# A change to a kernel

A Trainium2 kernel in raw Bass. Each change is traced through the code before it is run; then its result is given, and at the end why.

## The inputs

The reference program's inputs, by name, type and shape:

~~~text
x: float32 [12500, 64]
src: int32 [212500]
dst: int32 [212500]
edge_attr_64: float32 [212500, 64]
L0_gnn_W: float32 [64, 128]
L0_gnn_attn_l: float32 [2, 64]
L0_gnn_attn_r: float32 [2, 64]
L0_gnn_bn_gamma: float32 [64]
L0_gnn_bn_beta: float32 [64]
L1_gnn_W1: float32 [64, 64]
L1_gnn_a1s: float32 [64]
L1_gnn_a1d: float32 [64]
L1_gnn_b1: float32 [64]
L1_gnn_W2: float32 [64, 64]
L1_gnn_a2s: float32 [64]
L1_gnn_a2d: float32 [64]
L1_gnn_b2: float32 [64]
L1_gnn_W3: float32 [64, 64]
L1_gnn_a3s: float32 [64]
L1_gnn_a3d: float32 [64]
L1_gnn_b3: float32 [64]
~~~

## The kernel

This version passes the check below. Parts that the changes do not touch are left out, as marked.

~~~python
from contextlib import ExitStack
import concourse.bass as bass
from concourse import mybir
F32 = mybir.dt.float32
I32 = mybir.dt.int32
BF16 = mybir.dt.bfloat16
ALU = mybir.AluOpType
ACT = mybir.ActivationFunctionType
AX = mybir.AxisListType
P = 128
D = 64
NB = 125
CUTS = 5
Q = 18
CAP = P * Q
TAIL_AT = P * (Q - 1)
GROUP = 4
BANK = 512
CHUNKS = -(-Q // GROUP)
EARLY = 12
RING = 4
# ... lines 22 to 28 stand in the diff
    shape[axis] = count
    return wide.to_broadcast(shape)
def chunk_cols(g):
    return range(g * GROUP, min((g + 1) * GROUP, Q))
class Constants:
    def __init__(self, nc, ctx):
        def sb(name, shape, dt=F32):
            return ctx.enter_context(nc.sbuf_tensor(name, shape, dt))
        self.ident = sb("ident", [P, P])
        self.ones = sb("ones", [P, P])
        self.iota_nodes = sb("iota_nodes", [P, NB])
        self.eps = sb("eps", [P, 1])
        self.last_unit = sb("last_unit", [1, 1], I32)
        self.nc = nc
        self.taken = []
    def sem(self, name):
        self.taken.append(self.nc.alloc_semaphore(name=name))
        return self.taken[-1]
    def end_phase(self):
        self.nc.clear_and_free_semaphores(self.taken)
        self.nc.all_engine_barrier()
        self.taken = []
def wait_apart(eng, sem, value, passed):
    eng.wait_ge(sem, value)
    eng.sem_inc(passed, 1)
def own_steps(eng, chain, base=0):
    count = {}
    def step(ins, signal=None):
        signal, before = (chain, base) if signal is None else (signal, 0)
        count[id(signal)] = count.get(id(signal), 0) + 1
        ins.then_inc(signal, 1)
        eng.wait_ge(signal, before + count[id(signal)])
    step.taken = lambda: count[id(chain)]
    return step
# ... lines 63 to 66 left out
    rounds = -(-n_edges // CAP)
# ... lines 68 to 70 left out
        def sb(name, shape, dt=F32):
            return ctx.enter_context(nc.sbuf_tensor(name, shape, dt))
        def ps(name):
            return ctx.enter_context(nc.psum_tensor(name, [P, BANK], F32))
# ... lines 75 to 101 left out
        sums = sb("sums", [P, per_part + 1, 3])
        rnd = sb("rnd", [P, per_part + 1])
        edge0 = sb("edge0", [P, per_part + 1])
        always = sb("always", [P, 1])
        tail = sb("tail", [P, per_part])
        tails = [sb(f"tails{k}", [P, per_part]) for k in range(2)]
        earlier = sb("earlier", [P, P])
        ints = sb("ints", [P, per_part, 4], I32)
        floats = sb("floats", [P, per_part, 4])
        ps_sums, ps_columns = ps("ps_sums"), ps("ps_columns")
        ps_before, ps_falls, ps_steps, ps_ends, ps_total, ps_tails = (ps_columns[:, k:k + 1] for k in range(6))
        sem = con.sem
        dst_loaded, rows_gathered, stored = sem("dst_loaded"), sem("rows_gathered"), sem("list_stored")
        const_made, chain = sem("const_made"), sem("list_chain")
# ... lines 116 to 137 left out
            def _(ac):
                nodes.scalar(ac)
# ... lines 140 to 259 left out
    cols = slice(c * width, (c + 1) * width)
# ... lines 261 to 272 left out
    cols = slice(c * width, (c + 1) * width)
# ... lines 274 to 278 left out
    ac.activation(rstd, var, ACT.Sqrt, bias=con.eps[0:NB, 0:1], scale=1.0 / D).then_inc(from_act, 1)
# ... lines 280 to 323 left out
def store_chunks(sp, table, rows_out, nb, products_copied, stored):
    chunks = chunks_of(nb)
    width = nb // chunks
    for c in range(chunks):
        sp.wait_ge(products_copied, width // GROUP * (c + 1))
        cols = slice(c * width, (c + 1) * width)
        sp.dma_start(table.rearrange("(p b) d -> p b d", p=NB)[:, cols, :], rows_out[:, cols, :]
                     ).then_inc(stored, 16)
class FirstNodes:
    def __init__(self, nc, con, ctx, x, attn_l, attn_r, w, table, heads):
        def sb(name, shape, dt=F32):
            return ctx.enter_context(nc.sbuf_tensor(name, shape, dt))
        def ps(name):
            return ctx.enter_context(nc.psum_tensor(name, [P, BANK], F32))
        sem = con.sem
        self.con, self.x, self.attn, self.w, self.table, self.heads = con, x, (attn_l, attn_r), w, table, heads
        self.nb = nb = x.shape[0] // NB
        self.xs, self.sq = sb("n0_x", [NB, nb, D]), sb("n0_sq", [NB, nb, D])
        self.small = [sb(f"n0_small{k}", [NB, nb])[:, :] for k in range(3)]
        self.ws, self.wp = sb("n0_w", [D, heads * D]), sb("n0_wp", [D, 2, heads * D])
        self.wa = sb("n0_wa", [D, 2 * heads])
        self.rows_out = sb("n0_rows", [NB, nb, D + 2 * heads])
        self.h_t = [sb(f"n0_ht{k}", [D, BANK]) for k in range(2)]
        self.ps_t, self.ps_o = [ps(f"n0_pt{k}") for k in range(2)], [ps(f"n0_po{k}") for k in range(2)]
        self.loaded, self.w_loaded, self.chain = sem("n0_loaded"), sem("n0_w_loaded"), sem("n0_chain")
        self.to_act, self.from_act, self.wa_made = sem("n0_to_act"), sem("n0_from_act"), sem("n0_wa_made")
        self.turned, self.turned_copied, self.multiplied, self.products_copied, self.stored = (
            sem("n0_turned"), sem("n0_turned_copied"), sem("n0_multiplied"), sem("n0_products_copied"),
            sem("n0_stored"))
    def load(self, sp):
        sp.dma_start(self.xs[:, :, :], self.x.rearrange("(p b) d -> p b d", p=NB)).then_inc(self.loaded, 16)
        sp.dma_start(self.ws[:, :], self.w).then_inc(self.w_loaded, 16)
        for k, a in enumerate(self.attn):
            sp.dma_start(self.wp[:, k, :], a.rearrange("h d -> (h d)").partition_broadcast(D)
                         ).then_inc(self.w_loaded, 16)
    def store(self, sp):
        store_chunks(sp, self.table, self.rows_out, self.nb, self.products_copied, self.stored)
        sp.wait_ge(self.stored, 16 * chunks_of(self.nb))
    def vector(self, ve):
        step = own_steps(ve, self.chain)
        ve.wait_ge(self.w_loaded, 48)
# ... lines 365 to 367 left out
        ve.wait_ge(self.loaded, 16)
# ... lines 369 to 371 left out
    def scalar(self, ac):
        node_products_copy(ac, self.ps_t, self.ps_o, self.h_t, self.rows_out[:, :, D:], 2 * self.heads, self.nb,
                           self.turned, self.turned_copied, self.multiplied, self.products_copied,
                           lambda c: layer_norm_act(ac, self.con, self.xs, self.rows_out, self.sq, self.small,
                                                    self.nb, self.to_act, self.from_act, c))
    def tensor(self, te):
        te.wait_ge(self.wa_made, 1)
        node_products_pe(te, self.con, self.rows_out, self.ps_t, self.ps_o, self.h_t, self.wa[:, :],
# ... lines 380 to 386 stand in the diff
    sp.dma_start(a_s[:, :], a_src.partition_broadcast(D)).then_inc(loaded, 16)
    sp.dma_start(a_d[:, :], a_dst.partition_broadcast(D)).then_inc(loaded, 16)
def make_extended(ve, step, ext):
    wx, a_s, a_d, wp = ext
    for k, a in enumerate((a_s, a_d)):
        step(ve.tensor_tensor(wp[:, :], wx[:, 0:D], a[:, :], ALU.mult))
        step(ve.tensor_reduce(wx[:, D + k:D + k + 1], wp[:, :], AX.X, ALU.add))
def middle_nodes(nc, con, x, h0, gamma, beta, w, a_src, a_dst, x_mid, table, n_nodes):
    nb = n_nodes // NB
    with ExitStack() as ctx:
        def sb(name, shape, dt=F32):
            return ctx.enter_context(nc.sbuf_tensor(name, shape, dt))
        def ps(name):
            return ctx.enter_context(nc.psum_tensor(name, [P, BANK], F32))
        sem = con.sem
        xs, hs, sq = sb("n1_x", [NB, nb, D]), sb("n1_h", [NB, nb, D]), sb("n1_sq", [NB, nb, D])
        small = [sb(f"n1_small{k}", [NB, nb])[:, :] for k in range(3)]
        rows_out = sb("n1_rows", [NB, nb, ROW])
        gm, bt = sb("n1_gamma", [NB, D]), sb("n1_beta", [NB, D])
        part, stat, root = sb("n1_part", [NB, D]), sb("n1_stat", [NB, D]), sb("n1_root", [NB, D])
        ext = extend_weights(nc, sb, "n1", w, a_src, a_dst)
        h_t = [sb(f"n1_ht{k}", [D, BANK]) for k in range(2)]
# ... lines 409 to 415 stand in the diff
            sem("n1_turned"), sem("n1_turned_copied"), sem("n1_multiplied"), sem("n1_products_copied"),
            sem("n1_stored"))
        def by_feature(t):
            return t[:, :, :].rearrange("p b d -> p d b")
        with nc.Block() as block:
            @block.sync
            def _(sp):
                sp.dma_start(hs[:, :, :], h0.rearrange("(p b) d -> p b d", p=NB)).then_inc(loaded, 16)
                sp.dma_start(xs[:, :, :], x.rearrange("(p b) d -> p b d", p=NB)).then_inc(loaded, 16)
                sp.dma_start(gm[:, :], gamma.partition_broadcast(NB)).then_inc(loaded, 16)
                sp.dma_start(bt[:, :], beta.partition_broadcast(NB)).then_inc(loaded, 16)
# ... lines 427 to 437 stand in the diff
                step(ve.tensor_reduce(part[:, :], by_feature(hs), AX.X, ALU.add), part_made)
                ve.wait_ge(summed, 1)
                step(ve.tensor_scalar(stat[:, :], ps_stat[0:NB, 0:D], 1.0 / n_nodes, None, ALU.mult))
                step(ve.tensor_tensor(hs[:, :, :], hs[:, :, :], bcast(stat[:, :], 1, nb), ALU.subtract), centred)
                ve.wait_ge(squared, 1)
                step(ve.tensor_reduce(part[:, :], by_feature(sq), AX.X, ALU.add), part_made)
# ... lines 444 to 449 left out
                for c in range(chunks_of(nb)):
                    layer_norm_relu(ve, step, xs, hs, sq, small, nb, to_act, from_act, c)
            @block.scalar
            def _(ac):
                ac.wait_ge(centred, 1)
                ac.activation(sq[:, :, :], hs[:, :, :], ACT.Square).then_inc(squared, 1)
# ... lines 456 to 462 stand in the diff
            def _(te):
                for k in range(2):
# ... lines 465 to 471 stand in the diff
    unit_ints, unit_floats = units
    first = edge_attr is not None
    heads = 2 if first else 1
    row = D + 2 * heads
    part = D + 1
    vals = 2 * heads
    out_cols = D if (first or residual is not None) else ROW
    OUT_LAG = 3 if residual is None else 2
    PARTS = 3
    SCORE_AT = BANK // 2
    PROJ_AT = P
    MAX_AT = BANK // 2
    with ExitStack() as ctx:
        def sb(tag, shape, dt=F32):
            return ctx.enter_context(nc.sbuf_tensor(f"{name}_{tag}", shape, dt))
        def ps(tag):
            return ctx.enter_context(nc.psum_tensor(f"{name}_{tag}", [P, BANK], F32))
        def sem(tag):
            return con.sem(f"{name}_{tag}")
        def ring(make, tag, *args):
            return [make(f"{tag}{k}", *args) for k in range(RING)]
        def two(make, tag, *args):
            return [make(f"{tag}{k}", *args) for k in range(2)]
        def after(h):
            return (h + 1) % RING
        def before(h):
            return (h - 1) % RING
        unit_int = ring(sb, "unit_int", [1, 4], I32)
        store_int = sb("store_int", [1, 4], I32)
        unit_par = ring(sb, "unit_par", [P, 4])
        idx = ring(sb, "idx", [P, Q], I32)
        dst_ids = ring(sb, "dst_ids", [P, Q], I32)
        rows_in = ring(sb, "rows_in", [P, Q, row])
        own = ring(sb, "own", [NB, row])
        out_sb = ring(sb, "out_sb", [NB, out_cols])
        dst_local = sb("dst_local", [P, Q])
        onehot = ring(sb, "onehot", [P, Q, NB])
        onehot_t = sb("onehot_t", [NB, CAP], BF16)
        mask = sb("mask", [P, Q, NB], BF16)
        masked = sb("masked", [P, heads, Q, NB])
        part_max = two(sb, "part_max", [P, heads, NB])
        column_max = sb("column_max", [P, heads, NB])
        max_src = sb("max_src", [NB, heads])
        max_unit = sb("max_unit", [NB, heads])
        max_before = sb("max_before", [NB, heads])
        max_state = sb("max_state", [NB, heads])
        rescale = ring(sb, "rescale", [NB, heads])
# ... lines 519 to 525 left out
        acc = sb("acc", [NB, heads * part])
        inverse = sb("inverse", [NB, heads])
        result = sb("result", [NB, heads * D])
        result_t = sb("result_t", [heads * D, NB])
# ... lines 530 to 540 left out
            bias_sb = sb("bias_sb", [NB, D])
# ... lines 542 to 548 left out
        ps_edge, ps_acc, ps_out = ps("ps_edge"), ps("ps_acc"), ps("ps_out")
        int_loaded, idx_loaded, meta_loaded, own_loaded, gathered, stored, edges_loaded, res_loaded = (
            ring(sem, tag) for tag in ("int_loaded", "idx_loaded", "meta_loaded", "own_loaded",
                                      "gathered", "stored", "edges_loaded", "res_loaded"))
        rows_taken = ring(sem, "rows_taken")
        store_int_loaded, w_loaded, w_made, state_set = (
            sem("store_int_loaded"), sem("w_loaded"), sem("w_made"), sem("state_set"))
        chain = sem("chain")
        tails_set, tail_gathered, tail_ready = sem("tails_set"), sem("tail_gathered"), ring(sem, "tail_ready")
        passed_sp, passed_gp, passed_te = sem("passed_sp"), sem("passed_gp"), sem("passed_te")
        local_made, onehot_built, turned, onehot_copied, mask_made = (
            sem("local_made"), sem("onehot_built"), sem("turned"), sem("onehot_copied"), sem("mask_made"))
        pairs_turned, pairs_copied, scored, scores_copied, scores_ready = (
            sem("pairs_turned"), sem("pairs_copied"), sem("scored"), sem("scores_copied"), sem("scores_ready"))
        masked_made, columns_maxed, maxima_turned = (
            sem("masked_made"), sem("columns_maxed"), sem("maxima_turned"))
        split_made, expanded, logits_made, weights_made = (
            sem("split_made"), sem("expanded"), sem("logits_made"), sem("weights_made"))
        rows_weighted, aggregated = sem("rows_weighted"), sem("aggregated")
        result_made, result_turned, result_copied, projected, out_made = (
            sem("result_made"), sem("result_turned"), sem("result_copied"), sem("projected"), sem("out_made"))
        def last_round(eng):
            last = eng.value_load(con.last_unit[0:1, 0:1], min_val=0, max_val=unit_ints.shape[0] - 2 * RING)
            return eng.snap(last // RING)
        def unit_rounds(eng):
            return eng.snap(last_round(eng) + 1)
        with nc.Block() as block:
# ... lines 576 to 579 left out
                def node0_of(ints):
                    return sp.value_load(ints[0:1, 0:1], min_val=0, max_val=table.shape[0] - NB)
# ... lines 582 to 591 left out
                def wait_used(sem, value, wait):
                    if wait:
                        wait_apart(sp, sem, value, passed_sp)
# ... lines 595 to 610 left out
                def load_residual(n, h):
                    if residual is not None:
                        node0 = node0_of(unit_int[h])
                        if not isinstance(n, int):
                            wait_apart(sp, out_made, n + 2 - RING, passed_sp)
                        sp.dma_start(res_sb[h][:, :], residual[bass.ds(node0, NB), :]
                                     ).then_inc(res_loaded[h], 16)
                def store(u, h, k):
                    sp.dma_start(store_int[:, :], unit_ints[bass.ds(u, 1), :]).then_inc(store_int_loaded, 16)
                    wait_apart(sp, store_int_loaded, 16 * u + 16, passed_sp)
                    node0 = node0_of(store_int)
                    wait_apart(sp, stored[before(h)], 16 * k + 32 + 16 * (h > 0), passed_sp)
                    wait_apart(sp, out_made, u + OUT_LAG, passed_sp)
                    sp.dma_start(out[bass.ds(node0, NB), :], out_sb[h][:, :]).then_inc(stored[h], 16)
# ... lines 625 to 661 left out
                def gather(h, t, done):
                    gp.indirect_dma_start(rows_in[h][:, t, :], None, table[:, :],
                                          bass.IndirectOffsetOnAxis(ap=idx[h][:, t:t + 1], axis=0)
                                          ).then_inc(done, 16)
# ... lines 666 to 705 left out
                def localize(k, h):
                    ve.wait_ge(meta_loaded[h], 48 * k + 48)
                    ve.tensor_scalar(dst_local[:, :], dst_ids[h][:, :], unit_par[h][:, 0:1], None,
                                     ALU.subtract).then_inc(local_made, 1)
# ... lines 710 to 749 left out
                def begin_sums(n, h, step):
                    ve.wait_ge(result_made, n + 1)
                    step(ve.scalar_tensor_tensor(acc[:, :], acc[:, :], unit_par[h][0:NB, 1:2], self_row[:, :],
                                                 ALU.mult, ALU.add))
# ... lines 754 to 848 left out
                def copy_result(n):
                    if residual is None:
                        ac.wait_ge(result_turned, n + 1)
                        ac.activation(result_t[:, :], ps_out[0:heads * D, 0:NB], ACT.Copy if first else ACT.Relu
                                      ).then_inc(result_copied, 1)
                def copy_out(i, h, n):
                    if residual is None:
                        ac.wait_ge(projected, n + 1)
                        ac.wait_ge(stored[(h - 2) % RING], 16 * i + 16 + 16 * (h >= 2))
                        ac.activation(out_sb[(h - 2) % RING][:, :], ps_out[0:NB, PROJ_AT:PROJ_AT + out_cols], ACT.Copy,
                                      scale=1.0 / heads).then_inc(out_made, 1)
# ... lines 860 to 907 left out
            def _(te):
# ... lines 909 to 928 left out
                def project(n):
                    if residual is None:
                        te.wait_ge(result_copied, n + 1)
                        te.matmul(ps_out[0:NB, PROJ_AT:PROJ_AT + out_cols], result_t[:, :],
                                  w_heads[:, :] if first else ext[0][:, :]).then_inc(projected, 1)
                def turn_result(n):
                    if residual is None:
                        te.wait_ge(out_made, n + 1)
                        wait_apart(te, result_made, n + 1, passed_te)
                        te.transpose(ps_out[0:heads * D, 0:NB], result[:, :], con.ident[0:NB, 0:NB]
                                     ).then_inc(result_turned, 1)
                te.sem_inc(aggregated, RING - 1)
                te.wait_ge(result_turned, 1)
                if first:
                    te.wait_ge(w_made, 5)
                    turn_pairs(0, 0, 0)
                    score_pairs(0)
                elif next_weights:
                    te.wait_ge(w_made, 4)
                turn_onehot(0, 0)
                with te.Fori(0, rounds) as i:
                    for h in range(RING):
                        n = te.snap(RING * i + h)
                        te.wait_ge(columns_maxed, heads * n + heads)
                        for hd in range(heads):
                            ins = te.transpose(ps_edge[0:NB, MAX_AT + hd * P:MAX_AT + (hd + 1) * P],
                                               column_max[:, hd, :], con.ident[:, :])
                        ins.then_inc(maxima_turned, 1)
# ... lines 957 to 960 left out
                        for t in range(Q):
                            ins = te.matmul(ps_edge[:, PARTS * vals * t:PARTS * vals * (t + 1)],
                                            onehot_t[:, t * P:(t + 1) * P],
                                            node_split[:, :, :].rearrange("p s k -> p (s k)"))
                        ins.then_inc(expanded, 1)
# ... lines 966 to 974 left out
                        for t in range(Q):
                            ins = te.matmul(ps_acc[0:NB, 0:heads * part], onehot[h][:, t, :], weighted[:, t, :],
                                            start=t == 0, stop=t == Q - 1)
                        ins.then_inc(aggregated, 1)
                        if first:
                            turn_onehot(n + 1, after(h))
                n = te.snap(RING * rounds)
# ... lines 982 to 987 stand in the diff
    rounds = -(-n_edges // CAP)
    grid = -(-(blocks * rounds + 2 * RING) // P) * P
    def dram(name, shape, dt=F32):
        return nc.dram_tensor(name, shape, dt).ap()
    unit_ints, unit_floats = dram("unit_ints", (grid, 4), I32), dram("unit_floats", (grid, 4))
    h_in = dram("h_in", (n_nodes, D + 4))
    h_heads, x_mid = dram("h_heads", (n_nodes, D)), dram("x_mid", (n_nodes, D))
    tables = [dram(f"table{k}", (n_nodes, ROW)) for k in range(3)]
    units = unit_ints, unit_floats
    with ExitStack() as ctx:
        con = Constants(nc, ctx)
        list_units(nc, con, dst, unit_ints, unit_floats, n_nodes, n_edges,
                   lambda phase: FirstNodes(nc, con, phase, x, attn_l, attn_r, w0, h_in, 2))
        con.end_phase()
        attention_layer(nc, con, "heads", units, src, dst, h_in, h_heads,
                        edge_attr=edge_attr, attn_l=attn_l, w_out=w0)
        con.end_phase()
        middle_nodes(nc, con, x, h_heads, gamma, beta, w1, a1s, a1d, x_mid, tables[0], n_nodes)
# ... lines 1006 to 1014 stand in the diff
def kernel(**inputs):
    import numpy as np
    import concourse.bacc as bacc
    from concourse.bass_utils import run_bass_kernel_spmd
    arrays = {name: np.ascontiguousarray(inputs[name]) for name in NAMES}
    n_nodes, n_edges = arrays["x"].shape[0], arrays["src"].shape[0]
# ... lines 1021 to 1024 left out
    args = [nc.dram_tensor("in_" + name, arrays[name].shape, mybir.dt.from_np(arrays[name].dtype),
# ... lines 1026 to 1030 left out
~~~

## The check

Each version is built for the chip and then run in the instruction-level simulator with its race detector on. The run must end, and the outputs must be finite and agree with the reference within bounds. A version can fail by a data race, a semaphore race, a deadlock, NaN or inf, wrong values, a read of memory that it has not written, or a refusal by the build. The simulator fills memory that was never written with NaN and refuses most reads of bytes that still belong to an earlier tile. The race detector takes semaphore waits and drains, with what follows from them, as order. Queue order serves between TensorE's matmuls and transposes, except in the row-tile case below; on another engine it does not order a compute instruction's write after an earlier compute instruction's read, whatever the distance. It also counts as data races, when nothing orders them, two engines on one PSUM bank and 32-partition quadrant, reads included; two matmuls from different row tiles of one tiling mode into one bank and quadrant; and two Pool instructions in which different Q7 cores both read or both write the same 16 partitions, the cores being counted from each operand's start partition. A wait on an engine's compute instruction covers its earlier compute instructions. Most reads of SBUF or PSUM bytes last written under another tensor's name are refused, padding included.

## Change 1, to the kernel above

~~~diff
--- before.py
+++ after.py
@@ -22,7 +22,7 @@
 SLOPE = 0.2
 EPS = 1e-5
 BIG = float(2 ** 80)
-ROW = D + 2
+ROW = D + 3
 def bcast(ap, axis, count):
     wide = ap.unsqueeze(axis)
     shape = list(wide.shape)
@@ -380,7 +380,7 @@
                          2 * self.heads, self.nb, self.from_act, self.turned, self.turned_copied,
                          self.multiplied, self.products_copied)
 def extend_weights(nc, sb, name, w, a_src, a_dst):
-    return sb(name + "_wx", [D, ROW]), sb(name + "_as", [D, D]), sb(name + "_ad", [D, D]), sb(name + "_wp", [D, D])
+    return sb(name + "_wx", [D, ROW - 1]), sb(name + "_as", [D, D]), sb(name + "_ad", [D, D]), sb(name + "_wp", [D, D])
 def load_extended(sp, ext, w, a_src, a_dst, loaded):
     wx, a_s, a_d, _ = ext
     sp.dma_start(wx[:, 0:D], w).then_inc(loaded, 16)
@@ -409,7 +409,7 @@
         ps_t, ps_o = [ps(f"n1_pt{k}") for k in range(2)], [ps(f"n1_po{k}") for k in range(2)]
         ps_stat = ps("n1_stat_ps")
         loaded, w_loaded, chain, w_made = sem("n1_loaded"), sem("n1_w_loaded"), sem("n1_chain"), sem("n1_w_made")
-        to_act, from_act = sem("n1_to_act"), sem("n1_from_act")
+        ones_made, to_act, from_act = sem("n1_ones_made"), sem("n1_to_act"), sem("n1_from_act")
         centred, squared, var_known, rooted = sem("n1_centred"), sem("n1_squared"), sem("n1_var"), sem("n1_rooted")
         part_made, summed, mid_made = sem("n1_part_made"), sem("n1_summed"), sem("n1_mid_made")
         turned, turned_copied, multiplied, products_copied, stored = (
@@ -427,11 +427,13 @@
                 load_extended(sp, ext, w, a_src, a_dst, w_loaded)
                 sp.wait_ge(mid_made, 1)
                 sp.dma_start(x_mid.rearrange("(p b) d -> p b d", p=NB), xs[:, :, :]).then_inc(stored, 16)
+                sp.wait_ge(ones_made, 1)
                 store_chunks(sp, table, rows_out, nb, products_copied, stored)
                 sp.wait_ge(stored, 16 + 16 * chunks_of(nb))
             @block.vector
             def _(ve):
                 step = own_steps(ve, chain)
+                ve.memset(rows_out[:, :, 0:1], 1.0).then_inc(ones_made, 1)
                 ve.wait_ge(w_loaded, 48)
                 make_extended(ve, own_steps(ve, w_made), ext)
                 ve.wait_ge(loaded, 64)
@@ -456,7 +458,7 @@
                 ac.wait_ge(summed, 2)
                 ac.activation(root[:, :], ps_stat[0:NB, 0:D], ACT.Sqrt, bias=con.eps[0:NB, 0:1],
                               scale=1.0 / n_nodes).then_inc(rooted, 1)
-                node_products_copy(ac, ps_t, ps_o, h_t, rows_out, ROW, nb, turned, turned_copied,
+                node_products_copy(ac, ps_t, ps_o, h_t, rows_out[:, :, 1:], ROW - 1, nb, turned, turned_copied,
                                    multiplied, products_copied,
                                    lambda c: layer_norm_act(ac, con, hs, hs, sq, small, nb, to_act, from_act, c))
             @block.tensor
@@ -465,7 +467,7 @@
                     te.wait_ge(part_made, k + 1)
                     te.matmul(ps_stat[0:NB, 0:D], con.ones[0:NB, 0:NB], part[:, :]).then_inc(summed, 1)
                 te.wait_ge(w_made, 4)
-                node_products_pe(te, con, hs, ps_t, ps_o, h_t, ext[0][:, :], ROW, nb, from_act, turned,
+                node_products_pe(te, con, hs, ps_t, ps_o, h_t, ext[0][:, :], ROW - 1, nb, from_act, turned,
                                  turned_copied, multiplied, products_copied)
 def attention_layer(nc, con, name, units, src, dst, table, out, edge_attr=None, attn_l=None, w_out=None,
                     bias=None, residual=None, next_weights=None):
@@ -982,6 +984,405 @@
                 project(n)
                 turn_result(n)
                 project(te.snap(n + 1))
+def plain_layer(nc, con, name, units, src, dst, table, out, bias, residual=None, next_weights=None):
+    unit_ints, unit_floats = units
+    part = D + 1
+    src_at, dst_at = part, part + 1
+    out_cols = D if residual is not None else ROW
+    OFF = RING
+    HALF, REST = Q // 2, 14
+    THIRD = Q // 3
+    IOTA_AT, MROW_AT, MAX_AT = 0, P, 2 * P
+    PROJ_AT = P
+    with ExitStack() as ctx:
+        def sb(tag, shape, dt=F32):
+            return ctx.enter_context(nc.sbuf_tensor(f"{name}_{tag}", shape, dt))
+        def ps(tag, banks=1):
+            return ctx.enter_context(nc.psum_tensor(f"{name}_{tag}", [P, banks * BANK], F32))
+        def sem(tag):
+            return con.sem(f"{name}_{tag}")
+        def ring(make, tag, *args):
+            return [make(f"{tag}{k}", *args) for k in range(RING)]
+        def two(make, tag, *args):
+            return [make(f"{tag}{k}", *args) for k in range(2)]
+        def after(h):
+            return (h + 1) % RING
+        def before(h, by=1):
+            return (h - by) % RING
+        unit_int = ring(sb, "unit_int", [1, 4], I32)
+        store_int = sb("store_int", [1, 4], I32)
+        unit_par = ring(sb, "unit_par", [P, 4])
+        idx = ring(sb, "idx", [P, Q], I32)
+        dst_ids = ring(sb, "dst_ids", [P, Q], I32)
+        rows_in = ring(sb, "rows_in", [P, Q, ROW])
+        own = ring(sb, "own", [NB, ROW])
+        out_sb = ring(sb, "out_sb", [NB, out_cols])
+        dst_local = sb("dst_local", [P, Q])
+        er_wide = sb("er_wide", [NB, P])
+        mask = two(sb, "mask", [P, Q, NB])
+        score_sb = sb("score_sb", [P, THIRD, NB])
+        small = sb("small", [P, Q - THIRD, NB])
+        prob = two(sb, "prob", [P, Q, NB])
+        top = sb("top", [P, THIRD, NB])
+        column_max = sb("column_max", [P, NB])
+        max_unit = sb("max_unit", [NB, 1])
+        max_before = sb("max_before", [NB, 1])
+        max_state = sb("max_state", [NB, 1])
+        max_wide = sb("max_wide", [NB, P])
+        rescale = ring(sb, "rescale", [NB, 1])
+        self_max = sb("self_max", [NB, 1])
+        self_row = two(sb, "self_row", [NB, part + 1])
+        acc = sb("acc", [NB, part])
+        inverse = sb("inverse", [NB, 1])
+        result = sb("result", [NB, D])
+        result_t = sb("result_t", [D, NB])
+        bias_sb = sb("bias_sb", [NB, D])
+        if residual is not None:
+            res_sb = ring(sb, "res_sb", [NB, D])
+        else:
+            ext = extend_weights(nc, sb, "ext", *next_weights)
+        ps_score = ps("ps_score", -(-(Q - THIRD) * NB // BANK))
+        ps_max, ps_er, ps_sums, ps_out = ps("ps_max"), ps("ps_er"), two(ps, "ps_sums"), ps("ps_out")
+        score_ps = ps_score[:, 0:(Q - THIRD) * NB].rearrange("p (t n) -> p t n", n=NB)
+        iota, max_row = (ps_max[:, at:at + NB] for at in (IOTA_AT, MROW_AT))
+        maxima = ps_max[0:NB, MAX_AT:MAX_AT + P]
+        er_row = ps_er[:, 0:NB]
+        sums = [t[0:NB, 0:part] for t in ps_sums]
+        ps_result, ps_proj = ps_out[0:D, 0:NB], ps_out[0:NB, PROJ_AT:PROJ_AT + ROW - 1]
+        int_loaded, idx_loaded, meta_loaded, own_loaded, gathered, stored, res_loaded = (
+            ring(sem, tag) for tag in ("int_loaded", "idx_loaded", "meta_loaded", "own_loaded",
+                                      "gathered", "stored", "res_loaded"))
+        store_int_loaded, w_loaded, w_made, state_set = (
+            sem("store_int_loaded"), sem("w_loaded"), sem("w_made"), sem("state_set"))
+        chain = sem("chain")
+        tails_set, tail_gathered, tail_ready = sem("tails_set"), sem("tail_gathered"), ring(sem, "tail_ready")
+        passed_sp, passed_gp, passed_te = sem("passed_sp"), sem("passed_gp"), sem("passed_te")
+        local_made, mask_made, unit_used = sem("local_made"), sem("mask_made"), sem("unit_used")
+        er_made, er_turned = sem("er_made"), sem("er_turned")
+        scored, tops_made, shrunk, scores_taken = sem("scored"), sem("tops_made"), sem("shrunk"), sem("scores_taken")
+        columns_maxed, maxima_turned = sem("columns_maxed"), sem("maxima_turned")
+        max_made, max_turned = sem("max_made"), sem("max_turned")
+        logits_made, weights_made, rescaled = sem("logits_made"), sem("weights_made"), sem("rescaled")
+        aggregated = sem("aggregated")
+        result_made, result_turned, result_copied, projected, out_made = (
+            sem("result_made"), sem("result_turned"), sem("result_copied"), sem("projected"), sem("out_made"))
+        def last_round(eng):
+            last = eng.value_load(con.last_unit[0:1, 0:1], min_val=0, max_val=unit_ints.shape[0] - 2 * RING)
+            return eng.snap(last // RING)
+        def unit_rounds(eng):
+            return eng.snap(last_round(eng) + 1)
+        with nc.Block() as block:
+            @block.sync
+            def _(sp):
+                last = last_round(sp)
+                rounds = sp.snap(last + 1)
+                def node0_of(ints):
+                    return sp.value_load(ints[0:1, 0:1], min_val=0, max_val=table.shape[0] - NB)
+                def load_window(tile, array, edge0, loaded):
+                    main, tail = array[bass.ds(edge0, TAIL_AT)], array[bass.ds(edge0 + TAIL_AT, P)]
+                    sp.dma_start(tile[:, 0:Q - 1], main.rearrange("(p t) -> p t", p=P)).then_inc(loaded, 16)
+                    sp.dma_start(tile[:, Q - 1:Q], tail.rearrange("(p t) -> p t", p=P),
+                                 allow_slow_non_contiguous=True).then_inc(loaded, 16)
+                def wait_used(sem, value, wait):
+                    if wait:
+                        wait_apart(sp, sem, value, passed_sp)
+                def load_unit(u, h, k, wait):
+                    wait_used(gathered[h], 16 * (Q - 1) * k, wait)
+                    wait_used(tail_ready[h], k, wait)
+                    sp.dma_start(unit_int[h][:, :], unit_ints[bass.ds(u, 1), :]).then_inc(int_loaded[h], 16)
+                    wait_apart(sp, int_loaded[h], 16 * k + 16, passed_sp)
+                    node0 = node0_of(unit_int[h])
+                    edge0 = sp.value_load(unit_int[h][0:1, 1:2], min_val=0, max_val=src.shape[0] - CAP)
+                    load_window(idx[h], src, edge0, idx_loaded[h])
+                    wait_used(local_made, RING * k + h + 1 - RING, wait)
+                    load_window(dst_ids[h], dst, edge0, meta_loaded[h])
+                    wait_used(unit_used, RING * k + h + 1 - RING, wait)
+                    sp.dma_start(unit_par[h][:, :], unit_floats[bass.ds(u, 1), :].to_broadcast([P, 4])
+                                 ).then_inc(meta_loaded[h], 16)
+                    sp.dma_start(own[h][:, :], table[bass.ds(node0, NB), :]).then_inc(own_loaded[h], 16)
+                def load_residual(n, h):
+                    if residual is not None:
+                        node0 = node0_of(unit_int[h])
+                        if not isinstance(n, int) or n >= 2:
+                            wait_apart(sp, out_made, n, passed_sp)
+                        sp.dma_start(res_sb[h][:, :], residual[bass.ds(node0, NB), :]
+                                     ).then_inc(res_loaded[h], 16)
+                def store(u, h, k):
+                    sp.dma_start(store_int[:, :], unit_ints[bass.ds(u, 1), :]).then_inc(store_int_loaded, 16)
+                    wait_apart(sp, store_int_loaded, 16 * u + 16, passed_sp)
+                    node0 = node0_of(store_int)
+                    wait_apart(sp, stored[before(h)], 16 * k + 32 + 16 * (h > 0), passed_sp)
+                    wait_apart(sp, out_made, u + OFF, passed_sp)
+                    sp.dma_start(out[bass.ds(node0, NB), :], out_sb[h][:, :]).then_inc(stored[h], 16)
+                sp.dma_start(bias_sb[:, :], bias.partition_broadcast(NB)).then_inc(w_loaded, 16)
+                if next_weights:
+                    load_extended(sp, ext, *next_weights, w_loaded)
+                for h in range(RING):
+                    sp.sem_inc(stored[h], 32)
+                for h in range(RING - 2, RING):
+                    sp.sem_inc(res_loaded[h], 16)
+                for h in range(RING):
+                    load_unit(h, h, 0, False)
+                for h in range(RING):
+                    load_residual(h, h)
+                    load_unit(RING + h, h, 1, True)
+                with sp.Fori(0, last) as i:
+                    for h in range(RING):
+                        n = sp.snap(RING * i + RING + h)
+                        load_residual(n, h)
+                        load_unit(n + RING, h, i + 2, True)
+                        store(sp.snap(RING * i + h), h, i)
+                for h in range(RING):
+                    store(sp.snap(RING * last + h), h, last)
+                for h in range(RING):
+                    wait_apart(sp, idx_loaded[h], 32 * rounds + 32, passed_sp)
+                    wait_apart(sp, meta_loaded[h], 48 * rounds + 48, passed_sp)
+                    wait_apart(sp, own_loaded[h], 16 * rounds + 16, passed_sp)
+                    wait_apart(sp, stored[h], 16 * rounds + 32, passed_sp)
+            @block.gpsimd
+            def _(gp):
+                rounds = unit_rounds(gp)
+                def gather(h, t, done):
+                    gp.indirect_dma_start(rows_in[h][:, t, :], None, table[:, :],
+                                          bass.IndirectOffsetOnAxis(ap=idx[h][:, t:t + 1], axis=0)
+                                          ).then_inc(done, 16)
+                for h in range(RING - 1):
+                    gp.memset(rows_in[h][:, Q - 1, :], 0.0).then_inc(tails_set, 1)
+                gp.memset(rows_in[RING - 1][:, :, :], 0.0).then_inc(tails_set, 1)
+                gp.wait_ge(tails_set, RING)
+                with gp.Fori(0, rounds) as i:
+                    for h in range(RING):
+                        n = gp.snap(RING * i + h)
+                        gp.wait_ge(aggregated, n + OFF - RING + 1)
+                        wait_apart(gp, idx_loaded[h], 32 * i + 32, passed_gp)
+                        has_tail = gp.value_load(unit_int[h][0:1, 2:3], min_val=0, max_val=1)
+                        tails = gp.value_load(unit_int[h][0:1, 3:4], min_val=1, max_val=unit_ints.shape[0])
+                        with gp.If(has_tail > 0):
+                            gather(h, Q - 1, tail_gathered)
+                        for t in range(Q - 1):
+                            gather(h, t, gathered[h])
+                        with gp.If(has_tail > 0):
+                            wait_apart(gp, tail_gathered, 16 * tails, passed_gp)
+                        gp.sem_inc(tail_ready[h], 1)
+            @block.vector
+            def _(ve):
+                rounds = unit_rounds(ve)
+                STEPS = 19
+                ve.wait_ge(w_loaded, 4 * 16 if next_weights else 16)
+                if next_weights:
+                    make_extended(ve, own_steps(ve, w_made), ext)
+                step = own_steps(ve, state_set)
+                step(ve.memset(acc[:, :], 0.0))
+                step(ve.memset(rescale[RING - 2][:, :], 1.0))
+                step(ve.memset(rescale[RING - 1][:, :], 1.0))
+                step(ve.memset(max_state[:, :], 0.0))
+                step(ve.memset(self_row[1][:, :], 0.0))
+                step(ve.memset(prob[1][:, :, :], 0.0))
+                step(ve.memset(sums[0], 0.0))
+                step(ve.tensor_copy(iota, con.iota_nodes[:, :]))
+                if residual is not None:
+                    step(ve.memset(res_sb[RING - 2][:, :], 0.0))
+                    step(ve.memset(res_sb[RING - 1][:, :], 0.0))
+                    ve.sem_inc(out_made, 1)
+                else:
+                    for h in range(RING):
+                        step(ve.memset(out_sb[h][:, 0:1], 1.0))
+                def localize(k, h):
+                    ve.wait_ge(meta_loaded[h], 48 * k + 48)
+                    ve.tensor_scalar(dst_local[:, :], dst_ids[h][:, :], unit_par[h][:, 0:1], None,
+                                     ALU.subtract).then_inc(local_made, 1)
+                def build_mask(n, h, step):
+                    tile = mask[h % 2][:, :, :]
+                    ve.wait_ge(local_made, n + 1)
+                    step(ve.tensor_tensor(tile, bcast(iota, 1, Q), bcast(dst_local[:, :], 2, NB), ALU.not_equal))
+                    ve.wait_ge(er_turned, n + 1)
+                    ve.scalar_tensor_tensor(tile, tile, -BIG, bcast(er_row, 1, Q), ALU.mult, ALU.add
+                                            ).then_inc(mask_made, 1)
+                def finish(i, h, n, step):
+                    k = before(h, 2)
+                    ve.wait_ge(rescaled, n + 1)
+                    ve.wait_ge(aggregated, n + OFF - 1)
+                    step(ve.scalar_tensor_tensor(acc[:, :], acc[:, :], rescale[k][:, 0:1], sums[h % 2],
+                                                 ALU.mult, ALU.add))
+                    step(ve.tensor_scalar(inverse[:, :], acc[:, 0:1], 1e-16, None, ALU.add))
+                    step(ve.reciprocal(inverse[:, :], inverse[:, :]))
+                    if residual is None:
+                        ve.wait_ge(result_turned, n + 1)
+                    ve.scalar_tensor_tensor(result[:, :], acc[:, 1:part], inverse[:, 0:1], bias_sb[:, :],
+                                            ALU.mult, ALU.add).then_inc(result_made, 1)
+                    if residual is not None:
+                        ve.wait_ge(result_made, n + 1)
+                        ve.wait_ge(res_loaded[k], 16 * i + 16)
+                        ve.wait_ge(stored[k], 16 * i + 16 + 16 * (h >= 2))
+                        ve.tensor_tensor(out_sb[k][:, :], result[:, :], res_sb[k][:, :], ALU.add
+                                         ).then_inc(out_made, 1)
+                def begin_sums(h, n, step):
+                    row = self_row[(h - 1) % 2]
+                    ve.wait_ge(result_made, n + 1)
+                    step(ve.scalar_tensor_tensor(acc[:, :], acc[:, :], row[:, 0:1], row[:, 1:part + 1],
+                                                 ALU.mult, ALU.add))
+                def begin(i, h, step):
+                    carries, begins = (unit_par[h][0:NB, k:k + 1] for k in (1, 2))
+                    row = self_row[h % 2]
+                    ve.wait_ge(own_loaded[h], 16 * i + 16)
+                    step(ve.tensor_tensor(self_max[:, :], own[h][:, src_at:src_at + 1], own[h][:, dst_at:dst_at + 1],
+                                          ALU.add))
+                    step(ve.scalar_tensor_tensor(self_max[:, :], self_max[:, :], SLOPE, self_max[:, :],
+                                                 ALU.mult, ALU.max))
+                    step(ve.tensor_scalar(self_max[:, :], self_max[:, :], begins, None, ALU.mult))
+                    step(ve.scalar_tensor_tensor(max_before[:, :], max_state[:, :], carries, self_max[:, :],
+                                                 ALU.mult, ALU.add))
+                    step(ve.tensor_copy(row[:, 0:2], unit_par[h][0:NB, 1:3]))
+                    step(ve.tensor_scalar(row[:, 2:part + 1], own[h][:, 1:part], begins, None, ALU.mult))
+                    ve.sem_inc(unit_used, 1)
+                def weigh(n, h, step):
+                    ve.wait_ge(scored, n + 1)
+                    step(ve.tensor_tensor(top[:, :, :], score_sb[:, :, :], score_ps[:, 0:THIRD, :], ALU.max))
+                    ve.tensor_tensor(top[:, :, :], top[:, :, :], score_ps[:, THIRD:2 * THIRD, :], ALU.max
+                                     ).then_inc(tops_made, 1)
+                    ve.wait_ge(tops_made, n + 1)
+                    step(ve.tensor_tensor(top[:, 0:3, :], top[:, 0:3, :], top[:, 3:6, :], ALU.max))
+                    step(ve.tensor_tensor(top[:, 0, :], top[:, 0, :], top[:, 1, :], ALU.max))
+                    ve.tensor_tensor(column_max[:, :], top[:, 0, :], top[:, 2, :], ALU.max
+                                     ).then_inc(columns_maxed, 1)
+                    tile = prob[h % 2]
+                    step(ve.scalar_tensor_tensor(tile[:, 0:THIRD, :], score_sb[:, :, :], SLOPE, score_sb[:, :, :],
+                                                 ALU.mult, ALU.max))
+                    ve.wait_ge(shrunk, n + 1)
+                    ve.tensor_tensor(tile[:, THIRD:Q, :], small[:, :, :], score_ps, ALU.max).then_inc(scores_taken, 1)
+                    ve.wait_ge(maxima_turned, n + 1)
+                    step(ve.tensor_reduce(max_unit[:, :], maxima, AX.X, ALU.max))
+                    step(ve.scalar_tensor_tensor(max_unit[:, :], max_unit[:, :], SLOPE, max_unit[:, :],
+                                                 ALU.mult, ALU.max))
+                    ve.tensor_tensor(max_wide[:, :], max_before[:, :].to_broadcast([NB, P]),
+                                     max_unit[:, :].to_broadcast([NB, P]), ALU.max).then_inc(max_made, 1)
+                    ve.wait_ge(max_made, n + 1)
+                    step(ve.tensor_tensor(rescale[h][:, :], max_before[:, :], max_wide[:, 0:1], ALU.subtract))
+                    step(ve.tensor_copy(max_state[:, :], max_wide[:, 0:1]))
+                    ve.wait_ge(max_turned, n + 1)
+                    ve.wait_ge(scores_taken, n + 2)
+                    ve.tensor_tensor(tile[:, :, :], tile[:, :, :], bcast(max_row, 1, Q), ALU.subtract
+                                     ).then_inc(logits_made, 1)
+                localize(0, 0)
+                build_mask(0, 0, step)
+                with ve.Fori(0, rounds) as i:
+                    for h in range(RING):
+                        n = ve.snap(RING * i + h)
+                        step = own_steps(ve, chain, ve.snap(n * STEPS))
+                        localize(i + (h == RING - 1), after(h))
+                        build_mask(n + 1, after(h), step)
+                        finish(i, h, n, step)
+                        begin_sums(h, n, step)
+                        begin(i, h, step)
+                        weigh(n, h, step)
+                        assert step.taken() == STEPS, step.taken()
+                n = ve.snap(RING * rounds)
+                step = own_steps(ve, chain, ve.snap(n * STEPS))
+                finish(rounds, 0, n, step)
+                begin_sums(0, n, step)
+                finish(rounds, 1, ve.snap(n + 1), step)
+            @block.scalar
+            def _(ac):
+                rounds = unit_rounds(ac)
+                def widen_er(n, k, h):
+                    ac.wait_ge(own_loaded[h], 16 * k + 16)
+                    if not isinstance(n, int):
+                        ac.wait_ge(er_turned, n)
+                    ac.activation(er_wide[:, :], own[h][:, dst_at:dst_at + 1].to_broadcast([NB, P]), ACT.Copy
+                                  ).then_inc(er_made, 1)
+                def copy_result(n):
+                    if residual is None:
+                        ac.wait_ge(result_turned, n + 2)
+                        ac.activation(result_t[:, :], ps_result, ACT.Relu).then_inc(result_copied, 1)
+                def copy_out(i, h, n):
+                    if residual is None:
+                        k = before(h, 2)
+                        ac.wait_ge(projected, n + 1)
+                        ac.wait_ge(stored[k], 16 * i + 16 + 16 * (h >= 2))
+                        ac.activation(out_sb[k][:, 1:ROW], ps_proj, ACT.Copy
+                                      ).then_inc(out_made, 1)
+                if residual is None:
+                    ac.sem_inc(out_made, 1)
+                    ac.wait_ge(state_set, 12)
+                ac.sem_inc(rescaled, 2)
+                ac.sem_inc(weights_made, 1)
+                ac.sem_inc(scores_taken, 1)
+                widen_er(0, 0, 0)
+                with ac.Fori(0, rounds) as i:
+                    for h in range(RING):
+                        n = ac.snap(RING * i + h)
+                        widen_er(n + 1, i + (h == RING - 1), after(h))
+                        ac.wait_ge(gathered[h], 16 * (Q - 1) * i + 16 * (Q - 1))
+                        ac.wait_ge(tail_ready[h], i + 1)
+                        ac.wait_ge(mask_made, n + 1)
+                        ac.wait_ge(scores_taken, n + 1)
+                        for t in range(Q):
+                            ins = ac.activation(score_sb[:, t, :] if t < THIRD else score_ps[:, t - THIRD, :],
+                                                mask[h % 2][:, t, :], ACT.Identity,
+                                                bias=rows_in[h][:, t, src_at:src_at + 1])
+                        ins.then_inc(scored, 1)
+                        ac.wait_ge(tops_made, n + 1)
+                        ac.activation(small[:, :, :], score_ps, ACT.Copy, scale=SLOPE).then_inc(shrunk, 1)
+                        copy_result(n)
+                        ac.wait_ge(logits_made, n + 1)
+                        ac.activation(prob[h % 2][:, :, :], prob[h % 2][:, :, :], ACT.Exp).then_inc(weights_made, 1)
+                        ac.activation(rescale[h][:, :], rescale[h][:, :], ACT.Exp).then_inc(rescaled, 1)
+                        copy_out(i, h, n)
+                for h in range(2):
+                    n = ac.snap(RING * rounds + h)
+                    copy_result(n)
+                    copy_out(rounds, h, n)
+            @block.tensor
+            def _(te):
+                rounds = unit_rounds(te)
+                def turn_er(n):
+                    te.wait_ge(er_made, n + 1)
+                    if not isinstance(n, int):
+                        te.wait_ge(mask_made, n)
+                    te.transpose(er_row, er_wide[:, :], con.ident[0:NB, 0:NB]).then_inc(er_turned, 1)
+                def project(n):
+                    if residual is None:
+                        te.wait_ge(result_copied, n + 1)
+                        te.matmul(ps_proj, result_t[:, :], ext[0][:, :]
+                                  ).then_inc(projected, 1)
+                def turn_result(n):
+                    if residual is None:
+                        te.wait_ge(out_made, n + 1)
+                        wait_apart(te, result_made, n + 1, passed_te)
+                        te.transpose(ps_result, result[:, :], con.ident[0:NB, 0:NB]).then_inc(result_turned, 1)
+                def aggregate(h, cols):
+                    for t in cols:
+                        ins = te.matmul(sums[h % 2], prob[h % 2][:, t, :], rows_in[h][:, t, 0:part],
+                                        start=t == 0, stop=t == Q - 1)
+                    if Q - 1 in cols:
+                        ins.then_inc(aggregated, 1)
+                te.sem_inc(aggregated, OFF - 1)
+                te.sem_inc(result_turned, 1)
+                te.wait_ge(tails_set, RING)
+                te.wait_ge(state_set, 12 if next_weights else 10)
+                if next_weights:
+                    te.wait_ge(w_made, 4)
+                turn_er(0)
+                with te.Fori(0, rounds) as i:
+                    for h in range(RING):
+                        n = te.snap(RING * i + h)
+                        turn_er(n + 1)
+                        te.wait_ge(weights_made, n + 1)
+                        aggregate(before(h), range(0, HALF))
+                        turn_result(n)
+                        te.wait_ge(columns_maxed, n + 1)
+                        te.transpose(maxima, column_max[:, :], con.ident[:, :]).then_inc(maxima_turned, 1)
+                        aggregate(before(h), range(HALF, REST))
+                        te.wait_ge(max_made, n + 1)
+                        te.transpose(max_row, max_wide[:, :], con.ident[0:NB, 0:NB]).then_inc(max_turned, 1)
+                        project(n)
+                        aggregate(before(h), range(REST, Q))
+                n = te.snap(RING * rounds)
+                te.wait_ge(weights_made, n + 1)
+                aggregate(RING - 1, range(Q))
+                for k in range(2):
+                    turn_result(te.snap(n + k))
+                    project(te.snap(n + k))
 def graph_network(nc, n_nodes, n_edges, x, src, dst, edge_attr, w0, attn_l, attn_r, gamma, beta, w1, a1s,
                   a1d, b1, w2, a2s, a2d, b2, w3, a3s, a3d, b3, out):
     blocks = n_nodes // NB
@@ -1006,9 +1407,8 @@
         plain = [(b1, (w2, a2s, a2d)), (b2, (w3, a3s, a3d)), (b3, None)]
         for k, (bias, following) in enumerate(plain):
             con.end_phase()
-            attention_layer(nc, con, f"plain{k}", units, src, dst, tables[k],
-                            tables[k + 1] if following else out, bias=bias, next_weights=following,
-                            residual=None if following else x_mid)
+            plain_layer(nc, con, f"plain{k}", units, src, dst, tables[k], tables[k + 1] if following else out,
+                        bias, residual=None if following else x_mid, next_weights=following)
 NAMES = ["x", "src", "dst", "edge_attr_64", "L0_gnn_W", "L0_gnn_attn_l", "L0_gnn_attn_r", "L0_gnn_bn_gamma",
          "L0_gnn_bn_beta", "L1_gnn_W1", "L1_gnn_a1s", "L1_gnn_a1d", "L1_gnn_b1", "L1_gnn_W2", "L1_gnn_a2s",
          "L1_gnn_a2d", "L1_gnn_b2", "L1_gnn_W3", "L1_gnn_a3s", "L1_gnn_a3d", "L1_gnn_b3"]
~~~

### Trace

1. Hunks in order.
- `ROW` goes from 66 to 67.
- `extend_weights` makes `wx` `[D, ROW - 1]`, 66 columns.
- Middle phase: semaphore `ones_made`, a sync wait before `store_chunks`, and a memset of `rows_out[:, :, 0:1]`. Products go to `rows_out[:, :, 1:]`, width 66.
- New `plain_layer`: new SBUF rings, PSUM tiles, about 64 semaphores and five engine programs.
- `graph_network` calls it for the three plain layers.

2. Row layout. Column 0 is 1, columns 1 to 64 are features, `src_at` = 65, `dst_at` = 66. In the middle phase the memset fills column 0 and the products fill 1 to 66. The store waits on `ones_made` and on `products_copied`. In plain layers 0 and 1 VectorE writes `out_sb[h][:, 0:1]`, ScalarE waits `state_set` 12 before any `copy_out`, and `copy_out` writes `1:ROW`. Every table column has a writer. `FirstNodes` already passes a sliced `rows_out` to the copy helper.

3. Do the builder counts hold? Vector steps per unit: `build_mask` 1, `finish` 3, `begin_sums` 1, `begin` 6, `weigh` 8 (top, 0:3, 0 with 1, prob, reduce, leaky, rescale, max_state). The sum is 19, equal to `STEPS`. `state_set`: 8, plus 4 for `out_sb` or 2 for `res_sb`, gives 12 or 10, as TensorE waits. `w_loaded`: 16 + 48 = 64.

4. PSUM: 12*125 = 1500 floats, 3 banks, then `ps_max`, `ps_er`, two `ps_sums` and `ps_out`: 8 banks. Matmuls stay within one bank; only ScalarE and VectorE cross banks in `score_ps`, and the Trainium skill's page on advanced engine details allows one instruction to read several banks. No Vector instruction takes two PSUM tensors: mask with `iota` and `dst_local`, then `tile` and `er_row`; `small` with `score_ps`. SBUF: `rows_in` 19296, `mask` 18000, `prob` 18000, the others below 20 KiB, far under the limit.

5. `ps_max` holds `iota`, `max_row` and `maxima`. Can TensorE write while VectorE reads `iota`? `build_mask(n+1)` reads `iota` before `columns_maxed` n+1, and the `maxima` transpose waits for that. `max_row` is written after `max_made`, which follows the reduce of `maxima`. VectorE reads `max_row` after `max_turned`, and the next TensorE write needs the next `columns_maxed`, issued after that read on the same engine and covered by its signal. Does a transpose destroy `iota`? The Trainium skill's PSUM page says that `first_mm` clears bits and not data, and the outputs use other columns.

6. `ps_er`: `turn_er(m)` waits `er_made` m+1 and `mask_made` m, so the preceding mask has been read. `er_wide` is rewritten only after `er_turned` m. For m = 1: `er_turned` 1, made by `turn_er(0)`.

7. Score tiles. ScalarE at n waits `scores_taken` n+1. ScalarE gives 1 and `weigh(n)` raises it to n+2. Two engines add here: can VectorE's first increment meet ScalarE's first wait? It follows `scored`, hence that wait. VectorE's wait for 2 needs both. Within a unit, VectorE reads `score_ps` up to `tops_made`, ScalarE reads it after that and signals `shrunk`, then VectorE reads again. The same bank is never read by both at once.

8. Lag of sums. `aggregated` starts at 3; TensorE iteration m treats unit m-1 and leaves 4+m. `finish(n)` waits n+3, so unit n-2 is done.
- n=0 reads `sums[0]`, memset; `rescale[2]` = 1.
- n=1 reads `sums[1]`, made in iteration 0 from zeroed `prob[1]` and zeroed `rows_in[3]`.
- n=4 reads `sums[0]` with unit 2 and `rescale[2]`; `rescaled` has 2+3 = 5 = n+1 after unit 2.
TensorE overwrites `sums[n%2]` in iteration n+1 after `weights_made` n+2, which follows `logits_made` of unit n, later than `finish(n)`. The rewrite of `prob[h%2]` in `weigh(n)` has the same `aggregated` wait before it.

9. `rows_in`: gather n waits `aggregated` n+1. n=3 needs 4, the end of iteration 0, which read zeroed `rows_in[3]`. n=4 needs 5, the end of unit 0. ScalarE's bias reads precede `weights_made`, so they are covered.

10. `own` and `unit_par` are reloaded after `unit_used`, incremented after waited steps. Is ScalarE's read of `own` covered? Before `begin(n)`, `build_mask(n+1)` waited `er_turned` n+2, which follows `er_made` n+2, so `widen_er(n)` has ended. `localize` is covered by `local_made`. `self_row` has two slots: `begin_sums` at n reads slot (n-1)%2, `begin` writes n%2.

11. Result path without residual. `result_turned` starts at 1, so `finish(n)` waits for the transpose of n-1. `turn_result(n)` waits `out_made` n+1, after `copy_out(n-1)`. `project(n)` waits `result_copied` n+1, and `copy_out(n)` waits `projected` n+1. The `ps_out` bank is handed over each time, which also separates the K=125 and K=64 matmuls.

12. Deadlock. Before the loop sync needs `unit_used` 1 to 4. VectorE iteration 3 needs `res_loaded[1]`, loaded at h=1, and `meta_loaded[0]` 96 from the load of unit 4. `load_residual(2)` waits `out_made` 2, given by `finish(0)`. In the loop, `unit_used` 7 needs `finish(6)`, which waits `stored[0]` 48, and `store(0)` was issued two slots earlier. `unit_used` 8 needs `stored[1]` 48, stored at h=1. `store(0)` waits `out_made` 4 = `finish(2)`. Last: unit 4r-1 needs 4r+3, given by `finish(4r+1)`, whose `aggregated` 4r+4 comes from the tail aggregate. ScalarE's `copy_result(n)` stands before its `logits_made` wait, yet `turn_result(n)` on TensorE precedes its `columns_maxed` wait, so no cycle forms.

13. Values. A masked score is about -2^80 and finite; leaky by max commutes with the column maximum. `acc` gets carries*acc + [begins, features*begins], with the self maximum as `max_before`, so the self weight is exp(0). Column 0 sums the weights. The idle units n=0,1 give 0*1e16 plus bias, finite, and are not stored. That `unit_par` columns 1 and 2 are carries and begins rests on left-out lines for column 2; column 1 matches the old `begin_sums`.

14. Forecast: no fault found. The riskiest new access is VectorE's read of `iota` in the bank TensorE transposes into, closed by `te.wait_ge(columns_maxed, n + 1)` and `ve.wait_ge(max_turned, n + 1)`. Some doubt remains over left-out helpers. The version should pass.

Verdict before the run: it passes the check (chance of passing: 81 in 100).

### Result

The version passed the check. It also gave the right result on a Trainium2 chip.

## Why change 1 passed

A near version failed with a data race:

~~~text
PsumBankConflict: PSUM bank conflict (core 0): Activation READ(plain0_ps_score) and the earlier DVE READ(plain0_ps_score) both use PSUM bank 0, partitions 0-31, and nothing orders them: the earlier instruction is DVE instruction #3785 and engine Activation is only synchronized with DVE instructions through #3770.
Prior Instruction I-5827 : DVE TensorTensor wait:S[plain0_scored]>=R[DVE_tmp_5771] out=[dt.float32@plain0_top_set:[[750, 128], [1, 750]]] in=[dt.float32@plain0_score_sb_set:[[750, 128], [1, 750]], dt.float32@plain0_ps_score_set:[[1536, 128], [1, 750]]] op=AluOpType.max  update:S[plain0_chain]++1
[cut]
~~~

From that version to this one:

~~~diff
--- before.py
+++ after.py
@@ -1060,5 +1060,5 @@
         local_made, mask_made, unit_used = sem("local_made"), sem("mask_made"), sem("unit_used")
         er_made, er_turned = sem("er_made"), sem("er_turned")
-        scored, shrunk, scores_taken = sem("scored"), sem("shrunk"), sem("scores_taken")
+        scored, tops_made, shrunk, scores_taken = sem("scored"), sem("tops_made"), sem("shrunk"), sem("scores_taken")
         columns_maxed, maxima_turned = sem("columns_maxed"), sem("maxima_turned")
         max_made, max_turned = sem("max_made"), sem("max_turned")
@@ -1168,5 +1168,5 @@
             def _(ve):
                 rounds = unit_rounds(ve)
-                STEPS = 20
+                STEPS = 19
                 ve.wait_ge(w_loaded, 4 * 16 if next_weights else 16)
                 if next_weights:
@@ -1239,5 +1239,7 @@
                     ve.wait_ge(scored, n + 1)
                     step(ve.tensor_tensor(top[:, :, :], score_sb[:, :, :], score_ps[:, 0:THIRD, :], ALU.max))
-                    step(ve.tensor_tensor(top[:, :, :], top[:, :, :], score_ps[:, THIRD:2 * THIRD, :], ALU.max))
+                    ve.tensor_tensor(top[:, :, :], top[:, :, :], score_ps[:, THIRD:2 * THIRD, :], ALU.max
+                                     ).then_inc(tops_made, 1)
+                    ve.wait_ge(tops_made, n + 1)
                     step(ve.tensor_tensor(top[:, 0:3, :], top[:, 0:3, :], top[:, 3:6, :], ALU.max))
                     step(ve.tensor_tensor(top[:, 0, :], top[:, 0, :], top[:, 1, :], ALU.max))
@@ -1320,5 +1322,5 @@
                                                 bias=rows_in[h][:, t, src_at:src_at + 1])
                         ins.then_inc(scored, 1)
-                        ac.wait_ge(scored, n + 1)
+                        ac.wait_ge(tops_made, n + 1)
                         ac.activation(small[:, :, :], score_ps, ACT.Copy, scale=SLOPE).then_inc(shrunk, 1)
                         copy_result(n)
~~~

`score_ps` could most easily have broken. It spans three PSUM banks, and in `weigh` VectorE reads all of it for the column maxima: `score_ps[:, 0:THIRD, :]` first, then `score_ps[:, THIRD:2 * THIRD, :]`. ScalarE reads all of it to fill `small`. The Trainium skill's PSUM page says two engines on one bank and quadrant collide, reads against reads included; the check applies the same rule.

The line that holds is `ac.wait_ge(tops_made, n + 1)` in front of the `small` activation. The second maximum raises `tops_made`, and the first has already been waited on through `step`. VectorE's last read of the banks waits `shrunk` n+1, and the next unit's score writes wait `scores_taken`. Each hand-over is therefore ordered.

The near version had `ac.wait_ge(scored, n + 1)` there. That is ScalarE's own signal and says nothing of VectorE. The message names that pair: an Activation read of `plain0_ps_score` against I-5827, the first `ALU.max`, whose input covers 750 columns, that is THIRD*NB, and which updates `plain0_chain`. ScalarE was synchronized with DVE only through #3770, while the read is #3785. Giving the second maximum its own signal takes one step off `chain`, so `STEPS` falls from 20 to 19.

The trace in hindsight. The forecast was right. Step 7 decided it: "ScalarE reads it after that and signals `shrunk`" is the hand-over whose absence failed the near version. Step 14 ranks the `iota` read as riskiest, but the run of the near version points to `score_ps`; the reasons given for `iota` still hold. Step 13 rested on left-out lines for `unit_par` column 2, and step 2 partly on the left-out copy helper; the correct outputs settle both doubts, as well as the liveness argument of step 12.

To carry over. When two engines both read one bank and quadrant of a PSUM tile, check that waits or drains order the second reader after the first reader's last read, as a wait on a signal raised by that read or by a later compute instruction of its engine does; a wait on the signal of the write that both read orders neither read against the other.
